# A change to a kernel

A Trainium2 kernel in raw Bass. Each change is traced through the code before it is run; then its result is given, and at the end why.

## The inputs

From the reference program:

~~~python
kernel_name = 'mk_macaron_d2_jaxref_r8_97e4b3'
~~~

The reference program's inputs, by name, type and shape:

~~~text
L0_attn_x: float32 [32, 256, 128]
L0_attn_time_decay: float32 [128]
L0_attn_time_mix_k: float32 [1, 1, 128]
L0_attn_time_mix_v: float32 [1, 1, 128]
L0_attn_time_mix_r: float32 [1, 1, 128]
L0_attn_Wk: float32 [128, 128]
L0_attn_Wv: float32 [128, 128]
L0_attn_Wr: float32 [128, 128]
L0_attn_Wo: float32 [128, 128]
L0_attn_ln_g: float32 [128]
L0_attn_ln_b: float32 [128]
L0_ffn_gate_w: float32 [128, 8]
L0_ffn_w1: float32 [8, 128, 512]
L0_ffn_w2: float32 [8, 512, 128]
L1_attn_Wq: float32 [128, 128]
L1_attn_Wk: float32 [128, 128]
L1_attn_Wv: float32 [128, 128]
L1_attn_Wo: float32 [128, 128]
L1_attn_Wig: float32 [128, 4]
L1_attn_big: float32 [4]
L1_attn_Wfg: float32 [128, 4]
L1_attn_bfg: float32 [4]
L1_attn_norm_w: float32 [4, 32]
L1_attn_Wdown: float32 [128, 128]
L1_ffn_w_gate: float32 [128, 8]
L1_ffn_w_g: float32 [8, 128, 176]
L1_ffn_w_u: float32 [8, 128, 176]
L1_ffn_w_d: float32 [8, 176, 128]
~~~

## The kernel

This version passes the check below. Parts that the changes do not touch are left out, as marked.

~~~python
import itertools
import math
from contextlib import ExitStack
import concourse.bass as bass
from concourse import mybir
F32 = mybir.dt.float32
F32R = mybir.dt.float32r
U32 = mybir.dt.uint32
I32 = mybir.dt.int32
BF16 = mybir.dt.bfloat16
ACT = mybir.ActivationFunctionType
ALU = mybir.AluOpType
AX = mybir.AxisListType
P = 128
B, T, C = 32, 256, 128
TP = T // P
NT = B * TP
E = 8
H0 = 512
HC = H0 // P
CAP = 2 * T // E
SLOTS = E * CAP
EP = E // 2
# ... lines 24 to 26 left out
NH, DH = 4, 32
# ... lines 28 to 35 left out
def need(eng, sem, value):
    if isinstance(value, int) and value <= 0:
        return
    eng.wait_ge(sem, value)
# ... lines 40 to 52 left out
class Layer:
    def stand(self, layer, run):
        self.layer, self.run, self.o = layer, run, run * B
# ... lines 56 to 58 left out
    def moments_next(self, dve, b, u):
        if self.has(b):
            self.sh.moments.moments_of(dve, self.layer + 1, b - self.o, u)
    def scale_next(self, pool, b, u):
        if self.has(b):
            self.sh.moments.scale(pool, self.layer + 1, b - self.o, u)
    def has(self, b):
        return not isinstance(b, int) or inside(b - self.o)
# ... lines 67 to 92 left out
class Shared:
    def __init__(self, nc, ctx, args):
# ... lines 95 to 98 left out
        self.ident = m.take("ident", [P, P])
# ... lines 100 to 106 left out
        self.psum = ctx.enter_context(nc.psum_tensor("banks", [P, 8, 512], F32))
        self.banks = [self.psum[:, i, :] for i in range(8)]
# ... lines 109 to 111 left out
        self.x_done = self.sem("x_done")
# ... lines 113 to 119 left out
    def constants(self, pool):
        nc = self.nc
        pool.memset(self.ident[:, :], 0.0).then_inc(self.consts, 1)
# ... lines 123 to 128 left out
        pool.affine_select(out=self.ident[:, :], in_=self.ident[:, :], compare_op=ALU.not_equal, fill=1.0,
# ... lines 130 to 132 left out
class Moments:
# ... lines 134 to 147 left out
    def moments_of(self, dve, layer, b, u):
# ... lines 149 to 152 left out
        self.take(dve, n, 1, b, slice(0, TP), u)
    def scale(self, pool, layer, b, u):
        if layer < len(LAYERS) and inside(b):
            self.rstd(pool, layer, b, 1, b, slice(0, TP), u)
    def moments_first(self, dve, between=None):
        for c in range(XC):
            dve.wait_ge(self.sh.x_loaded[c], 16)
            self.take(dve, FB * c, FB, FB * c, slice(0, FB * TP), c % 2)
# ... lines 161 to 164 left out
    def scale_first(self, pool):
        for c in range(XC):
            self.rstd(pool, 0, c, FB, FB * c, slice(0, FB * TP), c % 2)
# ... lines 168 to 176 left out
    def rstd(self, pool, layer, k, count, b, tiles, u):
        n, ch = layer * B + b, self.chains[layer]
        sm = self.small[:, u, :, tiles]
        flat = lambda t: t[:, bass.ds(b, count), :].rearrange("p a t -> p (a t)")
# ... lines 181 to 184 left out
        pool.tensor_tensor(flat(self.nm), mean, one, ALU.mult)
        ch.link(pool, pool.tensor_scalar(sm[:, 0, :], var, 1.0, EPS_LN, ALU.mult, ALU.add))
        if ch.per > 1:
# ... lines 188 to 192 left out
            i = pool.tensor_tensor(flat(self.rs), sm[:, 1, :], sm[:, 3, :], ALU.mult)
        else:
            i = pool.tensor_tensor(flat(self.rs), sm[:, 0, :], half, ALU.pow)
        ch.end()
        i.then_inc(self.scaled, count)
class Normed:
# ... lines 199 to 205 left out
    def gpsimd(self, pool, b, u, xn_free, other=0):
        apart(pool, self.sh.moments.scaled, self.layer * B + b - self.o + 1, self.sh.passed)
        xn_free()
        self.spread(pool, b, u, self.centred, self.done, other)
    def spread(self, pool, b, u, centred, done, other=0):
# ... lines 211 to 257 left out
class Top2(Layer):
# ... lines 259 to 262 left out
    RT = RB * TP
# ... lines 264 to 271 left out
    def __init__(self, sh, tag, w, dispatch, mem):
# ... lines 273 to 281 left out
        self.xT = f("xT", [P, 2, T])
# ... lines 283 to 285 left out
        self.wide = f("wide", [P, 2, RT, G])
# ... lines 287 to 300 left out
        self.pt, self.psc, self.prk = bk[0:2], bk[2:4], bk[4:6]
        self.pu, self.ph, self.py, self.px = (sh.psum[:, 0:2, :], sh.psum[:, 2:4, :]), bk[4], bk[5:7], bk[7]
# ... lines 303 to 318 left out
        before = self.ORDER[:self.ORDER.index((part, r))]
        return self.begun() + sum(self.LINKS[name] for name, _ in before) + link
    def begun(self, more=0):
        return (sum(self.LINKS[name] for name, _ in self.ORDER) + 1) * (self.run + more) + 1
    def stand(self, layer, run):
        self.layer, self.run, self.o = layer, run, run * B
        self.x0 = layer * B - self.o
        self.n0 = self.NBLK * run
    def turns(self, m, ring):
        return (self.NBLK - m + ring - 1) // ring
    def ring(self, i, u, k, ring):
        m = (u + k) % ring
        return m, self.run * self.turns(m, ring) + self.RING // ring * i + (u + k) // ring + 1
# ... lines 332 to 345 left out
    def tensor(self, pe):
        sh, w, d, ident, o = self.sh, self.w, self.dispatch, self.sh.ident, self.o
        G, RT = self.PAIRS, self.RT
        def turn(k):
            pe.wait_ge(self.normed, o + k + 1)
            need(pe, self.xT_done, o + k - 1)
            for t in range(TP):
                i = pe.transpose(self.pt[k % 2][:, t * P:(t + 1) * P], self.pay[:, TP * k + t, 0:C], ident[:, :])
            i.then_inc(self.xT_ready, 1)
        def score(k):
# ... lines 356 to 359 left out
            for t in range(TP):
                c = (TP * i + t) * E
                m = pe.matmul(self.psc[r % 2][:, c:c + E], self.xT[:, k % 2, t * P:(t + 1) * P], w.gate[:, :], start=True, stop=True)
            m.then_inc(self.scored, 1)
        def rank(r):
            n, u = self.ROUNDS * self.run + r, r % 2
# ... lines 366 to 387 left out
        def turn_in(i, u):
# ... lines 389 to 391 left out
            pe.transpose(self.px[:, 0:P], self.xs[:, m, 0:C], ident[:, :]).then_inc(self.x_ready, 1)
# ... lines 393 to 409 left out
        def turn_h(i, u):
            pe.wait_ge(self.h_done, self.count(i, u))
            need(pe, self.hlo_done, self.count(i, u, -1))
            for n, at in enumerate(self.CHUNKS):
                m = pe.transpose(self.ph[:, n * P:(n + 1) * P], self.h[:, u % 2, at:at + P], ident[:, :])
            m.then_inc(self.h_ready, 1)
        def down(i, u):
# ... lines 417 to 421 left out
            for n, (tile, at) in enumerate(((w.w[:, first:], a), (w.mixed, p), (w.w[:, first + 2 * C:], b))):
                k = slice(n * P, (n + 1) * P)
# ... lines 424 to 443 left out
    def scalar(self, act):
        o = self.o
        def xT(k):
            act.wait_ge(self.xT_ready, o + k + 1)
            need(act, self.scored, o + k - 1)
            act.activation(self.xT[:, k % 2, :], self.pt[k % 2][:, 0:T], ACT.Copy).then_inc(self.xT_done, 1)
        def gate_exp(r):
            n = self.ROUNDS * self.run + r
            act.wait_ge(self.route, self.mark(r, self.GAP))
            act.activation(self.tk[:, 3, :], self.tk[:, 2, :], ACT.Exp).then_inc(self.gexp_done, 1)
        self.sh.start(act, self.layer * B)
        for k in range(B):
            xT(k)
# ... lines 457 to 461 left out
        def xhi(i, u):
            act.wait_ge(self.x_ready, self.count(i, u))
            need(act, self.up_done, self.count(i, u, -2))
            act.activation(self.xhi[:, u % 2, :], self.px[:, 0:P], ACT.Copy).then_inc(self.xhi_done, 1)
# ... lines 466 to 469 left out
        def hhi(i, u):
            act.wait_ge(self.h_ready, self.count(i, u))
            need(act, self.down_done, self.count(i, u, -4))
            act.activation(self.hhi[:, u % 4, :], self.ph[:, 0:3 * P], ACT.Copy).then_inc(self.hhi_done, 1)
        def yev(i, u):
            act.wait_ge(self.down_done, self.count(i, u))
            need(act, self.y_done, self.count(i, u, -2))
            act.activation(self.yl[:, u % 2, :], self.py[u % 2][:, 0:C], ACT.Copy).then_inc(self.yev_done, 1)
# ... lines 478 to 489 left out
    def vector(self, dve):
# ... lines 491 to 507 left out
        def choose(r):
            n, u = self.ROUNDS * self.run + r, r % 2
            tk = lambda c: self.tk[:, c, :]
            sc = self.psc[u][:, 0:RT * E8].rearrange("p (t e) -> p t e", e=E8)
# ... lines 512 to 549 left out
        def page(r):
            n, u = self.ROUNDS * self.run + r, r % 2
# ... lines 552 to 555 left out
            wide = lambda t: t.unsqueeze(1).to_broadcast([P, RT, G])
# ... lines 557 to 573 left out
            at, more = self.wide[:, 0, :, :], self.wide[:, 1, :, :]
            link(dve.tensor_tensor(at, rk[:, 0:RT, :], wide(pg(8)), ALU.add), (r, self.RANK_READ))
            link(dve.tensor_tensor(more, at, wide(pg(9)), ALU.is_ge))
            link(dve.tensor_tensor(more, more, wide(pg(7)), ALU.mult))
# ... lines 578 to 614 left out
        def total(i, u):
            v, n = self.ring(i, u, -self.YR, self.YR)
            dve.wait_ge(self.yev_done, self.count(i, u))
            if self.block(i, u, -self.YR) or self.run:
# ... lines 619 to 632 left out
        def update(b):
            dve.wait_ge(sh.x_loaded[b // FB], 16 * (self.run + 2))
            x = sh.X[:, TP * b:TP * b + TP, :]
            dve.tensor_tensor(x, x, self.yin[:, TP * b:TP * b + TP, :], ALU.add).then_inc(sh.x_done, 1)
        for b in range(B):
            update(b)
            if b:
                self.moments_next(dve, o + b - 1, (b - 1) % 2)
        self.moments_next(dve, o + B - 1, 1)
    def gpsimd(self, pool):
# ... lines 643 to 645 left out
        for r in range(self.ROUNDS):
            n = self.ROUNDS * self.run + r
            pool.wait_ge(self.slot_done, n + 1)
            for t in range(r * self.RT, (r + 1) * self.RT):
                pool.indirect_dma_start(d.region[self.run], bass.IndirectOffsetOnAxis(ap=self.slot[:, t:t + 1], axis=0),
                                        self.pay[:, t, :], None).then_inc(self.sent, 16)
        def send(i, u):
# ... lines 653 to 655 left out
            pool.indirect_dma_start(d.y[self.run], bass.IndirectOffsetOnAxis(ap=at, axis=0), self.y[:, u % self.YR, :], None,
# ... lines 657 to 661 left out
        for b in range(B):
            self.scale_next(pool, self.o + b, b % 2)
    def sync(self, sp):
# ... lines 665 to 667 left out
        sp.wait_ge(self.sent, 16 * NT * (self.run + 1))
        def load(i, u):
            m = u % self.RING
            v, n = self.ring(i, u, -self.RING, self.YR)
            if self.block(i, u, -self.RING) or self.run:
                need(sp, self.y_sent[v], 16 * n)
            sp.dma_start(self.xs[:, m, :], d.region[self.run][bass.ds(P * (self.RING * i + u), P), :]).then_inc(self.xs_in[m], 16)
# ... lines 675 to 678 left out
        for m in range(self.YR):
            sp.wait_ge(self.y_sent[m], 16 * self.turns(m, self.YR) * (self.run + 1))
        rows = d.y[self.run].rearrange("(n p) c -> p n c", p=P)
        for c in range(XC):
            part = slice(c * NT // XC, (c + 1) * NT // XC)
# ... lines 684 to 710 left out
class Choice(Layer):
    GB = 4
    NGRP = B // GB
    GS = GB * CAP
    BH = B // 2
    def __init__(self, sh, tag, w, mem):
        self.sh, self.w = sh, w
        self.norm = Normed(sh, tag, mem)
        f = lambda n, s, d=F32: mem.take(f"{tag}_{n}", s, d)
        self.xT = f("xT", [P, 2, T])
        self.first_end = mem.at
        self.slot_token = f("slot_token", [P, B, EP])
        self.slot_weight = f("slot_weight", [P, B, EP])
        self.xhi = f("xhi", [P, 2, TP, C], F32R)
        self.xlo = f("xlo", [P, 2, TP, C], F32R)
        self.token_row = f("token_row", [P, 2, SLOTS])
        self.pick = f("pick", [P, TP, SLOTS], F32R)
        self.spread = f("spread", [P, 2, EP, T], F32R)
        self.yw = f("yw", [P, 2, EP * C])
        self.yhi = f("yhi", [P, 2, EP * C], F32R)
        self.ylo = f("ylo", [P, 2, EP * C], F32R)
        self.hhi = f("hhi", [P, 2, HC, self.GS], F32R)
        self.hlo = f("hlo", [P, 2, HC, self.GS], F32R)
        self.h = f("h", [P, 2, 2 * self.GS])
        self.big = mem.at
        self.xin_hi = f("xin_hi", [P, 2, self.GB, SLOTS], F32R)
        self.xin_lo = f("xin_lo", [P, 2, self.GB, SLOTS], F32R)
        at = mem.at
        self.yT = f("yT", [P, 2, self.GB, SLOTS])
        end = mem.at
        mem.at = at
        g = lambda n, s, d=F32: mem.take(f"{tag}_c_{n}", s, d)
        self.max = g("max", [P, NT])
        self.sum = g("sum", [P, NT])
        self.prob = g("prob", [P, TP, B, E])
        self.ranked = g("ranked", [P, 2, 2, T])
        self.best = g("best", [P, 2, CAP])
        self.best_at = g("best_at", [P, 2, CAP], U32)
        self.best_atf = g("best_atf", [P, 2, CAP])
        self.twice = g("twice", [P, 2, 2, 2, CAP])
        mem.at = max(end, mem.at)
        bk = sh.banks
        self.ph, self.py, self.pghi, self.pglo = bk[0:2], (bk[2], bk[7]), bk[3], bk[4]
        self.pback, self.psc, self.pxt = bk[5], bk[6], bk[7]
# ... lines 755 to 761 stand in the diff
        self.row_in = [s("token_row_in0"), s("token_row_in1")]
        self.pick_done, self.pick_used = s("pick_done"), s("pick_used")
        self.xa_done, self.xa_centred, self.xhi_done, self.xlo_done = s("xa_done"), s("xa_centred"), s("xhi_done"), s("xlo_done")
        self.gathered, self.xin_done = s("gathered"), s("xin_done")
# ... lines 766 to 772 stand in the diff
    def has_group(self, g):
        return not isinstance(g, int) or inside(g - self.o // self.GB, self.NGRP)
    def back(self, g, e):
        return self.GB * (g - 1) + (e - 1) // 2
    def late(self, g, e):
        return self.GB * (g - 1) + (e - 3) // 2
    def pfirst(self, u):
        return self.sh.banks[7][:, T:2 * T] if self.ahead else self.sh.banks[u][:, 0:T]
    def first_norm(self, pool, b, u):
        self.norm.gpsimd(pool, b, u, lambda: apart(pool, self.xT_ready, b - 1, self.sh.passed), self.o)
    def turn_first(self, pe, b, u):
        pe.wait_ge(self.norm.done, b + 1)
        need(pe, self.xT_done, b if self.ahead else b - 1)
        for t in range(TP):
            i = pe.transpose(self.pfirst(u)[:, t * P:(t + 1) * P], self.norm.xn[:, u, t, :], self.sh.ident[:, :])
        i.then_inc(self.xT_ready, 1)
    def first_xT(self, act, b, u):
        act.wait_ge(self.xT_ready, b + 1)
        need(act, self.scored, b - 1)
        act.activation(self.xT[:, u, :], self.pfirst(u), ACT.Copy).then_inc(self.xT_done, 1)
    def score(self, pe, b, u):
        pe.wait_ge(self.xT_done, b + 1)
        for t in range(TP):
            o = self.psc[:, bass.ds(t * B * E + (b - self.o) * E, E)]
            i = pe.matmul(o, self.xT[:, u, t * P:(t + 1) * P], self.w.gate[:, :], start=True, stop=True)
        i.then_inc(self.scored, 1)
# ... lines 799 to 805 stand in the diff
                    pe.transpose(self.pback[:, h * T + t * P:h * T + (t + 1) * P], src, ident[:, :]).then_inc(self.probT_ready, 1)
            for h in range(2):
                pe.wait_ge(self.twice_done, 2 * self.run + h + 1)
                for n in range(2):
                    src = self.twice[:, h, n, :, :].rearrange("p a j -> p (a j)")
                    i = pe.transpose(self.pxt[:, h * T + n * P:h * T + (n + 1) * P], src, ident[:, :])
                i.then_inc(self.slots_ready, 1)
        def gather(q, uq, gp, t, banks=None, free=0):
            hi, lo = banks or (self.pghi, self.pglo)
            pe.wait_ge(self.pick_done, TP * q + t + 1)
            if t == 0:
                pe.wait_ge(self.xlo_done, q + 1)
                need(pe, self.xin_done, q - free)
            pe.matmul(hi[:, :], self.xhi[:, uq, t, :], self.pick[:, t, :], start=(t == 0), stop=(t == TP - 1))
            i = pe.matmul(lo[:, :], self.xlo[:, uq, t, :], self.pick[:, t, :], start=(t == 0), stop=(t == TP - 1))
            i.then_inc(self.pick_used, 1)
        def up(g, gp, e):
            n = E * g + e
            if e == 0:
                pe.wait_ge(self.xin_done, self.GB * (g + 1))
            hi = self.xin_hi[:, gp, :, e * CAP:(e + 1) * CAP]
            lo = self.xin_lo[:, gp, :, e * CAP:(e + 1) * CAP]
            for c in range(HC):
                if c % 2 == 0:
                    need(pe, self.gelu_done, 2 * n + c // 2 - 1)
                o = self.ph[c // 2][:, (c % 2) * GS:(c % 2 + 1) * GS]
                k = slice(c * P, (c + 1) * P)
                pe.matmul(o, w.w1_hi[:, e, k], hi, start=True, stop=False)
                pe.matmul(o, w.w1_hi[:, e, k], lo, start=False, stop=False)
                i = pe.matmul(o, w.w1_lo[:, e, k], hi, start=False, stop=True)
                if c % 2:
                    i.then_inc(self.w1_done, 1)
        def down(g, e):
            n = E * g + e
            ue = e % 2
            pe.wait_ge(self.hlo_done, 2 * n + 2)
            need(pe, self.yev_done, n - 1)
            o = self.py[ue][:, 0:GS]
            for c in range(HC):
                pe.matmul(o, w.w2_hi[:, e, c, :], self.hhi[:, ue, c, :], start=(c == 0), stop=False)
                pe.matmul(o, w.w2_hi[:, e, c, :], self.hlo[:, ue, c, :], start=False, stop=False)
                i = pe.matmul(o, w.w2_lo[:, e, c, :], self.hhi[:, ue, c, :], start=False, stop=(c == HC - 1))
            i.then_inc(self.w2_done, 1)
        def turn(b, gp, bb):
            if bb == 0:
                pe.wait_ge(self.yev_done, 2 * (b + self.GB))
            need(pe, self.yw_done, b)
            for n in range(EP):
                i = pe.transpose(self.pback[:, n * P:(n + 1) * P], self.yT[:, gp, bb, n * P:(n + 1) * P], ident[:, :])
            i.then_inc(self.ytr_done, 1)
# ... lines 856 to 869 stand in the diff
                    up(g, gp, e)
                if e == 0 and self.has_group(g - 1):
                    down(g - 1, E - 1)
                if e and self.has_group(g):
# ... lines 874 to 879 stand in the diff
                    if self.has(self.late(g, e)):
                        scatter(self.late(g, e), ((e - 3) // 2) % 2)
        sh.start(pe, self.layer * B)
        pe.wait_ge(sh.consts, sh.N_CONSTS)
        pe.wait_ge(w.gate_in, 16)
        def first(b, u):
            if self.has(b + 1):
                self.turn_first(pe, b + 1, 1 - u)
            self.score(pe, b, u)
        if not self.ahead:
            self.turn_first(pe, self.o, 0)
            pipeline(pe, first, 0, B - 1, 2, B - 3, self.o)
        turn_choice()
        w.ready(pe)
        for q in range(self.GB):
            for t in range(TP):
                gather(self.o + q, q % 2, 0, t, self.first_banks[q % 2], 1 if q else 0)
        self.groups(pe, step)
    def scalar(self, act):
        GS = self.GS
        def gathered(q, gp, bb, banks=None):
            act.wait_ge(self.pick_used, TP * (q + 1))
            if bb == 0:
                need(act, self.w1_done, 4 * q - 16)
            hi, lo = banks or (self.pghi, self.pglo)
            act.activation(self.xin_hi[:, gp, bb, :], hi[:, :], ACT.Copy)
            act.activation(self.xin_lo[:, gp, bb, :], lo[:, :], ACT.Copy).then_inc(self.xin_done, 1)
        def gelu(g, e):
            n = E * g + e
            for c in range(2):
                act.wait_ge(self.w1_done, 2 * n + c + 1)
                need(act, self.hlo_done, 2 * n + c - 1)
                act.activation(self.h[:, c, :], self.ph[c][:, :], ACT.Gelu).then_inc(self.gelu_done, 1)
        def hhi(g, e):
            n = E * g + e
            need(act, self.w2_done, n - 1)
            for c in range(2):
                act.wait_ge(self.gelu_done, 2 * n + c + 1)
                o = self.hhi[:, e % 2, 2 * c:2 * c + 2, :].rearrange("p c s -> p (c s)")
                act.activation(o, self.h[:, c, :], ACT.Copy).then_inc(self.hhi_done, 1)
        def yev(g, gp, e):
            n = E * g + e
            act.wait_ge(self.w2_done, n + 1)
            if e == 0:
# ... lines 924 to 931 stand in the diff
                if e == 0 and self.has_group(g - 1):
                    yev(g - 1, 1 - gp, E - 1)
                if e and self.has_group(g):
                    yev(g, gp, e - 1)
                if e % 2 and self.has_group(g + 1):
                    gathered(self.GB * (g + 1) + e // 2, 1 - gp, e // 2)
# ... lines 938 to 946 stand in the diff
        self.groups(act, step)
    def vector(self, dve):
        sh, X = self.sh, self.sh.X
        def softmax():
            by = lambda t: t.rearrange("p (n e) -> p n e", e=E)
            prob = by(self.prob[:, :, :, :].rearrange("p t b e -> p (t b e)"))
# ... lines 953 to 966 stand in the diff
            def link(ins):
                k[0] += 1
                ins.then_inc(self.rank_steps, 1)
                need(dve, self.rank_steps, k[0] - 1)
            dve.wait_ge(self.probT_ready, 2 * TP * (self.run + 1))
            for h in range(2):
                link(dve.tensor_copy(self.ranked[:, h, 0, :], self.pback[:, h * T:(h + 1) * T]))
            for r in range(rounds):
                eight = slice(8 * r, 8 * r + 8)
                for h in range(2):
                    link(dve.max(self.best[:, h, eight], self.ranked[:, h, r % 2, :]))
                for h in range(2):
                    now, later = self.ranked[:, h, r % 2, :], self.ranked[:, h, 1 - r % 2, :]
                    i = dve.max_index(self.best_at[:, h, eight], self.best[:, h, eight], now)
                    if r < rounds - 1:
                        i = dve.match_replace(later, self.best[:, h, eight], now, -1.0)
                    link(i)
            dve.wait_ge(self.rank_steps, k[0])
            for h in range(2):
                wide = lambda t: t[:, h, :].unsqueeze(1).to_broadcast([P, 2, CAP])
                dve.tensor_copy(self.best_atf[:, h, :], self.best_at[:, h, :])
                dve.tensor_copy(self.twice[:, h, 0, :, :], wide(self.best_at))
                dve.tensor_scalar(self.twice[:, h, 1, :, :], wide(self.best), 0.5, None, ALU.mult).then_inc(self.twice_done, 1)
        def slots(h):
            dve.wait_ge(self.slots_ready, 2 * (self.run + 1))
            for n, dst in enumerate((self.slot_token, self.slot_weight)):
                src = self.pxt[:, h * T + n * P:h * T + (n + 1) * P].rearrange("p (b n a) -> p b n a", n=EP, a=2)
                for a in range(2):
                    i = dve.tensor_copy(dst[a * CAP:(a + 1) * CAP, h * self.BH:(h + 1) * self.BH, :],
                                        src[a * CAP:(a + 1) * CAP, :, :, a])
            i.then_inc(self.slots_done, 1)
        def xlo(q, uq):
            dve.wait_ge(self.xhi_done, q + 1)
            dve.tensor_tensor(self.xlo[:, uq, :, :], self.norm.xn[:, uq, :, :], self.xhi[:, uq, :, :].bitcast(F32),
                              ALU.subtract).then_inc(self.xlo_done, 1)
        def pick(q, uq, t):
            if t == 0:
                dve.wait_ge(self.row_in[uq], 8 * (q - uq) + 16)
            need(dve, self.pick_used, TP * q + t - 1)
            dve.tensor_scalar(self.pick[:, t, :], self.token_row[:, uq, :], sh.iota_part[:, t:t + 1], None,
                              ALU.is_equal).then_inc(self.pick_done, 1)
        def hlo(g, e):
            n = E * g + e
            for c in range(2):
                dve.wait_ge(self.hhi_done, 2 * n + c + 1)
                k = slice(2 * c, 2 * c + 2)
                flat = lambda t: t[:, e % 2, k, :].rearrange("p c s -> p (c s)")
                dve.tensor_tensor(flat(self.hlo), self.h[:, c, :], flat(self.hhi).bitcast(F32),
                                  ALU.subtract).then_inc(self.hlo_done, 1)
        def weigh(b, ub):
            dve.wait_ge(self.ytr_done, b + 1)
            need(dve, self.ylo_done, b - 1)
            wide = self.slot_weight[:, bass.ds(b - self.o, 1), :].rearrange("p a n -> p (a n)").unsqueeze(2).to_broadcast([P, EP, C])
            by = lambda t: t.rearrange("p (n c) -> p n c", c=C)
            dve.tensor_tensor(by(self.yw[:, ub, :]), by(self.pback[:, :]), wide, ALU.mult).then_inc(self.yw_done, 1)
        def ylo(b, ub):
            dve.wait_ge(self.yhi_done, b + 1)
            dve.tensor_tensor(self.ylo[:, ub, :], self.yw[:, ub, :], self.yhi[:, ub, :].bitcast(F32),
                              ALU.subtract).then_inc(self.ylo_done, 1)
        def spread(b, ub):
            need(dve, self.scattered, b - 1)
            for n in range(EP):
                at = self.slot_token[:, bass.ds(b - self.o, 1), n]
# ... lines 1030 to 1038 stand in the diff
                q = self.GB * (g + 1) + e // 2
                if self.has_group(g + 1):
                    if e % 2 == 0:
                        xlo(q, (e // 2) % 2)
                    pick(q, (e // 2) % 2, e % 2)
                if e % 2 == 0:
                    b = self.late(g, e + 1)
# ... lines 1046 to 1052 stand in the diff
                    b = self.back(g, e)
# ... lines 1054 to 1061 stand in the diff
        if self.layer and not self.ahead:
            pipeline(dve, norm, 0, B - 1, 2, B - 3, self.o)
        if not self.layer:
            sh.moments.moments_first(dve, lambda c: [norm(b, b % 2) for b in range(FB * c, FB * c + FB)])
        softmax()
        rank()
        for h in range(2):
            slots(h)
        for q in range(self.GB):
            xlo(self.o + q, q % 2)
            for t in range(TP):
                pick(self.o + q, q % 2, t)
        self.groups(dve, step)
    def gpsimd(self, pool):
        sh = self.sh
        def again(q, uq):
            apart(pool, self.xlo_done, q - 1, sh.passed)
            self.norm.spread(pool, q, uq, self.xa_centred, self.xa_done)
            apart(pool, self.pick_used, TP * (q - 1), sh.passed)
            apart(pool, self.xa_done, q + 1, sh.passed)
            pool.tensor_scalar(self.xhi[:, uq, :, :], self.norm.xn[:, uq, :, :], 1.0, 0.0, ALU.mult, ALU.add).then_inc(self.xhi_done, 1)
        def yhi(b, ub):
            apart(pool, self.scattered, b - 1, sh.passed)
            apart(pool, self.yw_done, b + 1, sh.passed)
            pool.tensor_scalar(self.yhi[:, ub, :], self.yw[:, ub, :], 1.0, 0.0, ALU.mult, ALU.add).then_inc(self.yhi_done, 1)
        def step(g, gp):
            for e in range(1, E, 2):
                q = self.GB * (g + 1) + e // 2 + 1
                if self.has(q) and self.has_group(g + 1):
                    again(q, (e // 2 + 1) % 2)
# ... lines 1092 to 1098 stand in the diff
        for q in range(self.GB + 1):
            again(self.o + q, q % 2)
        self.groups(pool, step)
    def sync(self, sp):
        for h in range(2):
            sp.wait_ge(self.twice_done, 2 * self.run + h + 1)
            dst = self.token_dram[h * self.BH:(h + 1) * self.BH, :].rearrange("b (e j) -> (b e) j", e=E)
            sp.dma_start(dst, self.best_atf[:, h, :]).then_inc(self.tokens_stored, 16)
        sp.wait_ge(self.tokens_stored, 32 * (self.run + 1))
        def row(q, uq):
            need(sp, self.pick_done, TP * (q - 1))
            sp.dma_start(self.token_row[:, uq, :], self.token_dram[bass.ds(q - self.o, 1), :].to_broadcast([P, SLOTS])).then_inc(self.row_in[uq], 16)
        pipeline(sp, row, 0, B - 1, 2, B - 3, self.o)
class ChoiceWeights:
    def __init__(self, sh, mem):
        self.sh = sh
        self.w1_hi, self.w1_lo = (mem.take(f"ec_w1_{x}", [P, E, H0], F32R) for x in ("hi", "lo"))
        self.w2_hi, self.w2_lo = (mem.take(f"ec_w2_{x}", [P, E, HC, C], F32R) for x in ("hi", "lo"))
        self.gate = mem.take("ec_gate", [P, E])
        self.gate_in = sh.sem("ec_gate_in")
        self.split = None
        one = lambda t: t[:, :, :].rearrange("p e h -> p (e h)")
        two = lambda t: t[:, :, :, :].rearrange("p e k c -> p (e k c)")
        self.parts = [(one(self.w1_hi), one(self.w1_lo), "ec_w1"), (two(self.w2_hi), two(self.w2_lo), "ec_w2")]
    def sync(self, sp):
        sp.dma_start(self.gate[:, :], self.sh.args["ec_gate"]).then_inc(self.gate_in, 16)
        self.split.sync(sp)
    def ready(self, pe):
        self.split.ready(pe)
class Rwkv(Layer):
    COLS = ("decay", "mix_k", "mix_v", "mix_r", "ln_g", "ln_b")
    def __init__(self, sh, tag, mem):
        self.sh = sh
        self.norm = Normed(sh, tag, mem)
        f = lambda n, s, d=F32: mem.take(f"{tag}_{n}", s, d)
        self.cols = f("cols", [P, len(self.COLS)])
        self.rest = f("one_minus_mix", [P, 3])
        self.td = f("decay_exp", [P, 1])
        self.w = f("w", [P, 4, C])
        self.now = f("w_now", [P, 3, C])
        self.before = f("w_before", [P, 3, C])
# ... lines 1140 to 1150 left out
        self.z_done, self.out_done = s("z_done"), s("out_done")
# ... lines 1152 to 1161 left out
    def tensor(self, pe):
        sh, ident = self.sh, self.sh.ident
        def turn(b, u):
# ... lines 1165 to 1168 left out
            for t in range(TP):
                i = pe.transpose(self.px[:, t * P:(t + 1) * P], self.norm.xn[:, u, t, :], ident[:, :])
            i.then_inc(self.xT_ready, 1)
        def project(b, u):
# ... lines 1173 to 1175 left out
            for n, (o, done) in enumerate(((self.pkv[u][:, 0:T], None), (self.pkv[u][:, T:2 * T], self.kv_done),
                                           (self.pr[u][:, 0:T], self.r_done))):
                pe.matmul(o, self.now[:, n, :], self.x1[:, u, 1:T + 1], start=True, stop=False)
# ... lines 1179 to 1181 left out
        def out(b, u):
            pe.wait_ge(self.z_done, b + 1)
            need(pe, sh.x_done, self.x0 + b - 1)
            for t in range(TP):
                i = pe.matmul(self.po[u][:, t * C:(t + 1) * C], self.z[:, u, t * P:(t + 1) * P], self.w[:, 3, :],
                              start=True, stop=True)
            i.then_inc(self.out_done, 1)
# ... lines 1189 to 1205 left out
    def scalar(self, act):
# ... lines 1207 to 1211 left out
        def exps(b, u):
            act.wait_ge(self.kv_done, b + 1)
            need(act, self.scans_done, b - 1)
            act.activation(self.ek[:, u, :], self.pkv[u][:, 0:T], ACT.Exp).then_inc(self.ek_done, 1)
            act.wait_ge(self.r_done, b + 1)
            need(act, self.er1_done, b - 1)
            act.activation(self.er[:, u, :], self.pr[u][:, 0:T], ACT.Exp, scale=-1.0).then_inc(self.er_done, 1)
# ... lines 1219 to 1227 left out
        act.activation(self.td[:, :], self.cols[:, 0:1], ACT.Exp).then_inc(self.setup, 1)
# ... lines 1229 to 1231 left out
    def vector(self, dve):
        sh, X = self.sh, self.sh.X
        def mix(b, u):
# ... lines 1235 to 1247 left out
            need(dve, self.out_done, b - 1)
            dve.tensor_tensor(self.z[:, u, :], self.num[:, u, :], self.over[:, u, :], ALU.mult).then_inc(self.z_done, 1)
        def update(b, u):
            dve.wait_ge(self.out_done, b + 1)
            x = X[:, bass.ds(TP * b, TP), :]
            dve.tensor_tensor(x, x, self.po[u][:, 0:TP * C].rearrange("p (t c) -> p t c", t=TP), ALU.add).then_inc(sh.x_done, 1)
        def step(s, u):
            self.moments_next(dve, s - 2, u)
            if inside(s):
                mix(s, u)
            if inside(s - 1):
                update(s - 1, 1 - u)
# ... lines 1260 to 1266 left out
        for n in range(3):
            dve.tensor_scalar(self.now[:, n, :], self.w[:, n, :], self.cols[:, 1 + n:2 + n], None, ALU.mult).then_inc(self.setup, 1)
            dve.tensor_scalar(self.before[:, n, :], self.w[:, n, :], self.rest[:, n:n + 1], None, ALU.mult).then_inc(self.setup, 1)
        self.steps(dve, step)
    def gpsimd(self, pool):
# ... lines 1272 to 1277 left out
        def step(s, u):
# ... lines 1279 to 1282 left out
            self.scale_next(pool, s - 2, u)
# ... lines 1284 to 1289 left out
class Mlstm(Layer):
    TRI = T + P
    SERIES = 8
    def __init__(self, sh, tag, mem):
# ... lines 1294 to 1303 left out
        self.xT = f("xT", [P, 2, T])
# ... lines 1305 to 1312 left out
        self.r_cum, self.r_a, self.r_run, self.r_negrun, self.r_m, self.r_em = (
            g("row_" + n, [P, T]) for n in ("cum", "a", "run", "negrun", "m", "em"))
# ... lines 1315 to 1345 left out
        self.hn_done, self.hg_done, self.hT_ready, self.hT_done, self.out_done = (
            s("hn_done"), s("hg_done"), s("hT_ready"), s("hT_done"), s("out_done"))
# ... lines 1348 to 1367 left out
    def tensor(self, pe):
        sh, ident = self.sh, self.sh.ident
        def turn_first(b, u):
            pe.wait_ge(self.norm.done, b + 1)
            need(pe, self.xT_done, b - 1)
            for t in range(TP):
                i = pe.transpose(self.ps[u][:, t * P:(t + 1) * P], self.norm.xn[:, u, t, :], ident[:, :])
            i.then_inc(self.xT_ready, 1)
        def score(b, u):
# ... lines 1377 to 1379 left out
            for t in range(TP):
                o = self.pq[:, bass.ds(t * B * 2 * NH + b * 2 * NH, 2 * NH)]
                i = pe.matmul(o, self.xT[:, u, t * P:(t + 1) * P], self.wgate[:, :], start=True, stop=True)
            i.then_inc(self.scored, 1)
        def turn_gates():
            pe.wait_ge(self.gates, self.GATE_STEPS)
            for n, src in enumerate((self.g_lf, self.g_ig)):
                for t in range(TP):
                    i = pe.transpose(self.pvo[:, (TP * n + t) * P:(TP * n + t + 1) * P], src[:, t, :], ident[:, :])
# ... lines 1389 to 1391 left out
            for n, src in enumerate((self.r_a, self.r_em)):
                for t in range(TP):
                    i = pe.transpose(self.pav[:, (TP * n + t) * P:(TP * n + t + 1) * P], src[:, t * P:(t + 1) * P], ident[:, :])
            i.then_inc(self.cols_ready, 1)
        def turn(b, u):
            pe.wait_ge(self.xa_done, b + 1)
            need(pe, sh.x_done, self.x0 + b - 3)
            for t in range(TP):
                i = pe.transpose(self.pm[:, t * P:(t + 1) * P], self.norm.xn[:, u, t, :], ident[:, :])
            i.then_inc(self.yT_ready, 1)
        def project_qk(b, u):
            pe.wait_ge(self.yT_done, b + 1)
            need(pe, self.qk_done, b)
            pe.matmul(self.pq[:, 0:T], self.wq[:, :], self.xT[:, u, :], start=True, stop=True)
            pe.matmul(self.pq[:, T:2 * T], self.wk[:, :], self.xT[:, u, :], start=True, stop=True).then_inc(self.qk_ready, 1)
        def project_vo(b, u, t):
            need(pe, self.vo_done, b)
            i = pe.matmul(self.pvo[:, t * 2 * C:(t + 1) * 2 * C], self.xT[:, u, t * P:(t + 1) * P], self.wvo[:, :],
# ... lines 1410 to 1431 left out
        def turn_back(b, u, newest):
# ... lines 1433 to 1435 left out
            for t in range(TP):
                i = pe.transpose(self.pm[:, t * P:(t + 1) * P], self.hg[:, u, t, :], ident[:, :])
            i.then_inc(self.hT_ready, 1)
        def out(b, u):
            pe.wait_ge(self.hT_done, b + 1)
            for t in range(TP):
                i = pe.matmul(self.pm[:, t * C:(t + 1) * C], self.hT[:, u, t * P:(t + 1) * P], self.wd[:, :],
                              start=True, stop=True)
            i.then_inc(self.out_done, 1)
# ... lines 1445 to 1472 left out
    def scalar(self, act):
        def xT(b, u):
            act.wait_ge(self.xT_ready, b + 1)
            need(act, self.scored, b - 1)
            act.activation(self.xT[:, u, :], self.ps[u][:, 0:T], ACT.Copy).then_inc(self.xT_done, 1)
        def x2T(b, u):
            act.wait_ge(self.yT_ready, b + 1)
            need(act, self.vo_ready, b - 1)
            act.activation(self.xT[:, u, :], self.pm[:, 0:T], ACT.Copy).then_inc(self.yT_done, 1)
        def qk(b, u):
            act.wait_ge(self.qk_ready, b + 1)
            need(act, self.s_done, NH * (b - 1))
            act.activation(self.qs[:, u, :], self.pq[:, 0:T], ACT.Copy, scale=float(DH) ** -0.5)
            for h in range(NH):
                k = slice(DH * h, DH * h + DH)
                i = act.activation(self.ks[k, u, h, :], self.pq[k, T:2 * T], ACT.Copy)
            i.then_inc(self.qk_done, 1)
        def vo(b, u):
# ... lines 1491 to 1494 left out
            act.activation(self.vx[:, u, :, :, 0:DH], src[:, :, 0:C].rearrange("p t (h d) -> p t h d", h=NH), ACT.Copy)
            act.activation(self.th[:, u, :, :], src[:, :, C:2 * C], ACT.Tanh, scale=0.5).then_inc(self.vo_done, 1)
        def decay_later(b, u):
            act.wait_ge(self.row_in[u], 8 * (b - u) + 16)
            need(act, self.ct_done, NH * (b - 1))
            for h in range(NH):
                act.activation(self.logd[:, u, h, P:T], self.run_row[:, u, h, P:T], ACT.Exp,
                               bias=self.aT[:, 0, bass.ds(NH * b + h, 1)])
        def decay(b, u):
            act.wait_ge(self.logd_done, b + 1)
            d = self.logd[:, u, :, :].rearrange("p h (c n) -> p h c n", n=P)[:, :, 0:3:2, :]
            act.activation(d, d, ACT.Exp).then_inc(self.d_done, 1)
        def avc(b, u):
# ... lines 1508 to 1510 left out
            act.activation(self.av[:, u, :, :].rearrange("p a d -> p (a d)"), self.pav[:, 0:n], ACT.Copy).then_inc(self.avc_done, 1)
# ... lines 1512 to 1515 left out
        def hT(b, u):
            act.wait_ge(self.hT_ready, b + 1)
            need(act, self.out_done, b - 1)
            act.activation(self.hT[:, u, :], self.pm[:, 0:T], ACT.Copy).then_inc(self.hT_done, 1)
# ... lines 1520 to 1537 left out
        pipeline(act, xT, 0, B - 1, 2, B - 3)
# ... lines 1539 to 1541 left out
        act.activation(self.g_e[:, :, :], self.g_abs[:, :, :], ACT.Exp, scale=-1.0).then_inc(self.table_done, 1)
        act.wait_ge(self.rows, 5)
        act.activation(self.r_em[:, :], self.r_m[:, :], ACT.Exp, scale=-1.0).then_inc(self.table_done, 1)
# ... lines 1545 to 1551 left out
    def vector(self, dve):
        sh, X = self.sh, self.sh.X
        def gate_math():
# ... lines 1555 to 1560 left out
            wide = self.bias[:, :].unsqueeze(1).to_broadcast([P, NT, 2 * NH])
            link(dve.tensor_tensor(self.raw[:, :, :], self.pq[:, :].rearrange("p (n g) -> p n g", g=2 * NH), wide, ALU.add))
# ... lines 1563 to 1566 left out
            flat = lambda t: t[:, :, :].rearrange("p t n -> p (t n)")
            fg, e, s, s2, acc, acc2 = (flat(t) for t in (self.g_fg, self.g_e, self.g_s, self.g_s2, self.g_acc, self.g_acc2))
            link(dve.scalar_tensor_tensor(out=flat(self.g_abs), in0=fg, scalar=-1.0, in1=fg, op0=ALU.mult, op1=ALU.max))
            dve.wait_ge(self.table_done, 2)
            dve.tensor_scalar(flat(self.g_neg), fg, 0.0, None, ALU.min)
# ... lines 1572 to 1582 left out
            link(dve.scalar_tensor_tensor(out=flat(self.g_lf), in0=b, scalar=-2.0, in1=flat(self.g_neg), op0=ALU.mult, op1=ALU.add))
            assert k[0] == self.GATE_STEPS, k
        def row_math():
# ... lines 1586 to 1598 left out
            flat = lambda t: t[:, :, :].rearrange("p t n -> p (t n)")
            dve.tensor_copy(flat(self.aT), self.pav[:, 0:T])
            dve.tensor_copy(flat(self.emT), self.pav[:, T:2 * T])
# ... lines 1602 to 1621 left out
        def heads(b, u):
# ... lines 1623 to 1626 left out
            wide = lambda t: t.unsqueeze(2).to_broadcast([P, TP * NH, DH])
# ... lines 1628 to 1635 left out
            ch.link(dve, dve.tensor_tensor(by(self.hv), self.av[:, u, :, 0:DH], wide(n8[:, u, 1, :]), ALU.mult))
# ... lines 1637 to 1642 left out
        def gate_out(b, u):
            dve.wait_ge(self.hn_done, b + 1)
            need(dve, self.hT_ready, b - 1)
            flat = lambda t: t[:, u, :, :].rearrange("p t c -> p (t c)")
            dve.scalar_tensor_tensor(out=flat(self.hg), in0=flat(self.th), scalar=1.0, in1=flat(self.hn), op0=ALU.add,
                                     op1=ALU.mult).then_inc(self.hg_done, 1)
        def update(b):
            dve.wait_ge(self.out_done, b + 1)
            x = X[:, bass.ds(TP * b, TP), :]
            dve.tensor_tensor(x, x, self.pm[:, 0:TP * C].rearrange("p (t c) -> p t c", t=TP), ALU.add).then_inc(sh.x_done, 1)
        def step(s, u):
# ... lines 1654 to 1661 left out
            self.moments_next(dve, s - 3, 1 - u)
            if inside(s - 2):
                update(s - 2)
# ... lines 1665 to 1676 left out
        self.moments_next(dve, B - 1, 1)
    def gpsimd(self, pool):
        sh = self.sh
        def again(b, u):
            apart(pool, self.yT_ready, b - 1, sh.passed)
            self.norm.spread(pool, b, u, self.xa_centred, self.xa_done)
        by = lambda t, u: t[:, u, :, :].rearrange("p t (h d) -> p (t h) d", d=DH)
        wide = lambda t: t.unsqueeze(2).to_broadcast([P, TP * NH, DH])
        def centre(b, u):
# ... lines 1686 to 1690 left out
            pool.tensor_tensor(by(self.d, u), by(self.hv, u), wide(n8[:, u, 4, :]), ALU.add).then_inc(self.cen_done, 1)
        def scale(b, u):
# ... lines 1693 to 1699 left out
            pool.tensor_tensor(by(self.hn, u), by(self.d, u), wide(n8[:, u, 5, :]), ALU.mult).then_inc(self.hn_done, 1)
        def step(s, u):
# ... lines 1702 to 1707 left out
            self.scale_next(pool, s - 3, 1 - u)
# ... lines 1709 to 1717 left out
        self.scale_next(pool, B - 1, 1)
class Split:
    def __init__(self, sh, tag, parts, stage_mem, after):
        self.sh, self.parts, self.after = sh, parts, after
# ... lines 1722 to 1731 left out
    def scalar(self, act):
        act.wait_ge(self.loaded, 16 * len(self.parts))
        for (hi, _, _), st in zip(self.parts, self.stage):
            act.activation(hi, st, ACT.Copy).then_inc(self.hi, 1)
# ... lines 1736 to 1749 left out
def build(nc, args, out):
    with ExitStack() as ctx:
# ... lines 1752 to 1759 left out
        for n, kind in enumerate(LAYERS):
# ... lines 1761 to 1768 left out
            elif kind == "top2":
# ... lines 1770 to 1775 left out
            elif kind == "rwkv":
                mem.at = first["choice"].first_end if "choice" in first else above
                layer = Rwkv(sh, "rwkv", mem)
            elif kind == "mlstm":
# ... lines 1780 to 1783 left out
        def stand(n):
            layer, place, run = layers[n]
# ... lines 1786 to 1788 left out
            layer.stand(place, run)
# ... lines 1790 to 1792 left out
        def _(sp):
            part = [slice(c * NT // XC, (c + 1) * NT // XC) for c in range(XC)]
# ... lines 1795 to 1867 left out
~~~

## The check

Each version is built for the chip and then run in the instruction-level simulator with its race detector on. The run must end, and the outputs must be finite and agree with the reference within bounds. A version can fail by a data race, a semaphore race, a deadlock, NaN or inf, wrong values, a read of memory that it has not written, or a refusal by the build. The simulator fills memory that was never written with NaN and refuses most reads of bytes that still belong to an earlier tile.

## Change 1, to the kernel above

~~~diff
--- before.py
+++ after.py
@@ -755,7 +755,7 @@
         self.first_banks = ((self.pghi, self.pglo), bk[0:2])
         s = lambda n: sh.sem(f"{tag}_{n}")
         self.xT_ready, self.xT_done, self.scored = s("xT_ready"), s("xT_done"), s("scored")
-        self.soft, self.exp_done, self.prob_done = s("softmax_steps"), s("exp_done"), s("prob_done")
+        self.soft = s("softmax_steps")
         self.probT_ready, self.rank_steps, self.twice_done = s("probT_ready"), s("rank_steps"), s("twice_done")
         self.slots_ready, self.slots_done = s("slots_ready"), s("slots_done")
         self.tokens_stored = s("tokens_stored")
@@ -766,7 +766,7 @@
         self.w1_done, self.gelu_done, self.hhi_done, self.hlo_done = s("w1_done"), s("gelu_done"), s("hhi_done"), s("hlo_done")
         self.w2_done, self.yev_done, self.ytr_done = s("w2_done"), s("yev_done"), s("ytr_done")
         self.yw_done, self.yhi_done, self.ylo_done, self.spread_done = s("yw_done"), s("yhi_done"), s("ylo_done"), s("spread_done")
-        self.scattered = s("scattered")
+        self.scattered, self.out_done, self.turned = s("scattered"), s("out_done"), s("turned_out")
         self.token_dram = sh.nc.dram_tensor(f"{tag}_tokens", [B, SLOTS], F32).ap()
     def groups(self, eng, step):
         pipeline(eng, step, 0, self.NGRP + 1, 2, self.NGRP - 3, self.o // self.GB)
@@ -799,7 +799,7 @@
     def tensor(self, pe):
         sh, w, ident, GS = self.sh, self.w, self.sh.ident, self.GS
         def turn_choice():
-            pe.wait_ge(self.prob_done, self.run + 1)
+            pe.wait_ge(self.soft, 6 * self.run + 6)
             for h in range(2):
                 for t in range(TP):
                     src = self.prob[:, t, h * self.BH:(h + 1) * self.BH, :].rearrange("p b e -> p (b e)")
@@ -856,14 +856,18 @@
         def scatter(b, ub):
             pe.wait_ge(self.ylo_done, b + 1)
             pe.wait_ge(self.spread_done, b + 1)
+            need(pe, self.out_done, b)
+            for n in range(EP):
+                k = slice(n * C, (n + 1) * C)
+                pe.matmul(self.psc[:, 0:T], self.yhi[:, ub, k], self.spread[:, ub, n, :], start=(n == 0), stop=False)
+                i = pe.matmul(self.psc[:, 0:T], self.ylo[:, ub, k], self.spread[:, ub, n, :], start=False, stop=(n == EP - 1))
+            i.then_inc(self.scattered, 1)
+        def turn_out(b, ub):
+            pe.wait_ge(self.out_done, b + 1)
             need(pe, sh.x_done, self.x0 + b)
             for t in range(TP):
-                o = self.psc[:, t * C:(t + 1) * C]
-                for n in range(EP):
-                    sp = self.spread[:, ub, n, t * P:(t + 1) * P]
-                    pe.matmul(o, sp, self.yhi[:, ub, n * C:(n + 1) * C], start=(n == 0), stop=False)
-                    i = pe.matmul(o, sp, self.ylo[:, ub, n * C:(n + 1) * C], start=False, stop=(n == EP - 1))
-            i.then_inc(self.scattered, 1)
+                i = pe.transpose(self.psc[:, T + t * C:T + (t + 1) * C], self.xT[:, ub, t * P:(t + 1) * P], ident[:, :])
+            i.then_inc(self.turned, 1)
         def step(g, gp):
             for e in range(E):
                 if self.has_group(g):
@@ -874,6 +878,9 @@
                     down(g, e - 1)
                 if self.has_group(g + 1):
                     gather(self.GB * (g + 1) + e // 2, (e // 2) % 2, 1 - gp, e % 2)
+                now = self.GB * (g - 1) + e // 2 - 2
+                if e % 2 == 0 and self.has(now):
+                    turn_out(now, (e // 2) % 2)
                 if e % 2:
                     if self.has(self.back(g, e)):
                         turn(self.back(g, e), 1 - gp, (e - 1) // 2)
@@ -924,8 +931,15 @@
                 need(act, self.ytr_done, self.GB * (g - 1))
             src = self.py[e % 2][:, 0:GS].rearrange("p (b j) -> p b j", b=self.GB)
             act.activation(self.yT[:, gp, :, e * CAP:(e + 1) * CAP], src, ACT.Copy).then_inc(self.yev_done, 1)
+        def out(b, ub):
+            act.wait_ge(self.scattered, b + 1)
+            need(act, self.turned, b - 1)
+            act.activation(self.xT[:, ub, :], self.psc[:, 0:T], ACT.Copy).then_inc(self.out_done, 1)
         def step(g, gp):
             for e in range(E):
+                now = self.GB * (g - 1) + e // 2 - 2
+                if e % 2 == 0 and self.has(now):
+                    out(now, (e // 2) % 2)
                 if self.has_group(g):
                     gelu(g, e)
                     hhi(g, e)
@@ -938,9 +952,9 @@
         self.sh.start(act, self.layer * B)
         if not self.ahead:
             pipeline(act, lambda b, u: self.first_xT(act, b, u), 0, B - 1, 2, B - 3, self.o)
-        act.wait_ge(self.soft, 4 * self.run + 2)
+        act.wait_ge(self.soft, 6 * self.run + 2)
         flat = lambda t: t[:, :, :, :].rearrange("p t b e -> p (t b e)")
-        act.activation(flat(self.prob), flat(self.prob), ACT.Exp).then_inc(self.exp_done, 1)
+        act.activation(flat(self.prob), flat(self.prob), ACT.Exp).then_inc(self.soft, 1)
         self.w.split.scalar_once(act)
         for q in range(self.GB):
             gathered(self.o + q, 0, q, self.first_banks[q % 2])
@@ -953,14 +967,14 @@
             wide = lambda t: t[:, :].unsqueeze(2).to_broadcast([P, NT, E])
             dve.wait_ge(self.scored, self.o + B)
             dve.tensor_reduce(self.max[:, :], by(self.psc[:, :]), AX.X, ALU.max).then_inc(self.soft, 1)
-            dve.wait_ge(self.soft, 4 * self.run + 1)
+            dve.wait_ge(self.soft, 6 * self.run + 1)
             dve.tensor_tensor(prob, by(self.psc[:, :]), wide(self.max), ALU.subtract).then_inc(self.soft, 1)
-            dve.wait_ge(self.exp_done, self.run + 1)
+            dve.wait_ge(self.soft, 6 * self.run + 3)
             dve.tensor_reduce(self.sum[:, :], prob, AX.X, ALU.add).then_inc(self.soft, 1)
-            dve.wait_ge(self.soft, 4 * self.run + 3)
+            dve.wait_ge(self.soft, 6 * self.run + 4)
             dve.reciprocal(self.max[:, :], self.sum[:, :]).then_inc(self.soft, 1)
-            dve.wait_ge(self.soft, 4 * self.run + 4)
-            dve.tensor_tensor(prob, prob, wide(self.max), ALU.mult).then_inc(self.prob_done, 1)
+            dve.wait_ge(self.soft, 6 * self.run + 5)
+            dve.tensor_tensor(prob, prob, wide(self.max), ALU.mult).then_inc(self.soft, 1)
         def rank():
             rounds = CAP // 8
             k = [2 * (1 + 2 * rounds) * self.run]
@@ -1030,9 +1044,9 @@
                 i = dve.tensor_scalar(self.spread[:, ub, n, :], sh.iota_tok[:, :], at, None, ALU.is_equal)
             i.then_inc(self.spread_done, 1)
         def update(b):
-            dve.wait_ge(self.scattered, b + 1)
+            dve.wait_ge(self.turned, b + 1)
             x = X[:, bass.ds(TP * (b - self.o), TP), :]
-            dve.tensor_tensor(x, x, self.psc[:, 0:TP * C].rearrange("p (t c) -> p t c", t=TP),
+            dve.tensor_tensor(x, x, self.psc[:, T:2 * T].rearrange("p (t c) -> p t c", t=TP),
                               ALU.add).then_inc(sh.x_done, 1)
         def step(g, gp):
             for e in range(E):
@@ -1046,7 +1060,7 @@
                     if self.has(b):
                         ub = ((e - 2) // 2) % 2
                         ylo(b, ub)
-                    self.moments_next(dve, self.GB * (g - 1) + (e - 4) // 2, ((e - 4) // 2) % 2)
+                    self.moments_next(dve, self.GB * (g - 1) + (e - 6) // 2, ((e - 6) // 2) % 2)
                 if self.has_group(g):
                     hlo(g, e)
                 if e % 2:
@@ -1054,8 +1068,9 @@
                     if self.has(b):
                         weigh(b, ((e - 1) // 2) % 2)
                         spread(b, ((e - 1) // 2) % 2)
-                    if self.has(self.late(g, e)):
-                        update(self.late(g, e))
+                    now = self.GB * (g - 1) + e // 2 - 2
+                    if self.has(now):
+                        update(now)
         sh.start(dve, self.layer * B)
         dve.wait_ge(sh.consts, sh.N_CONSTS)
         norm = lambda b, u: self.norm.vector(dve, b, u, lambda: apart(dve, self.xT_ready, b - 1, sh.passed))
@@ -1092,7 +1107,7 @@
                 b = self.back(g, e)
                 if self.has(b):
                     yhi(b, ((e - 1) // 2) % 2)
-                self.scale_next(pool, self.GB * (g - 1) + (e - 5) // 2, ((e - 5) // 2) % 2)
+                self.scale_next(pool, self.GB * (g - 1) + (e - 7) // 2, ((e - 7) // 2) % 2)
         sh.start(pool, self.layer * B)
         self.w.split.rest_once(pool)
         pool.wait_ge(self.xT_ready, self.o + B)
~~~

### Trace

1. Hunks in order.
- Semaphore lists: `exp_done` and `prob_done` go; `out_done` and `turned` come. The count is unchanged.
- `turn_choice`: waits `soft` at 6·run+6.
- `scatter`: now gives [C, T] in `psc[:, 0:T]` (bank 6), and waits `out_done` instead of `x_done`.
- New `turn_out`: transposes `xT[:, ub]` into `psc[:, T:2T]` (bank 6 again), increments `turned`.
- PE `step`: calls `turn_out(now)` at even e.
- ACT: new `out` copies `psc[:, 0:T]` to `xT`; called at the head of even e.
- ACT and DVE softmax: `soft` counts six per run.
- DVE `update`: waits `turned`, reads `psc[:, T:2 * T]`, and moves to `now`.
- `moments_next` and `scale_next`: shifted by one batch.

2. Does a `soft` wait admit two different increments? For run 0: DVE max gives 1. DVE waits 1, and the subtract gives 2. ACT waits 2, and the Exp gives 3. DVE waits 3, and the sum gives 4; it waits 4, reciprocal gives 5; it waits 5, the product gives 6. PE waits 6. Run 1 starts at 7 after `scored`. Each increment follows a wait for its predecessor, so two incrementing engines do no harm. Every printed `4 * self.run` became `6 * self.run`.

3. Operands. `pe.matmul(self.psc[:, 0:T], self.yhi[:, ub, k], self.spread[:, ub, n, :], ...)`: stationary is [128 slots, 128 C], moving is [128 slots, 256], output is [128, 256] fp32, 1 KiB within one bank. Both inputs are F32R. The result is the transpose of the old one. `turn_out` takes a 128×128 F32 block of `xT` and the F32 `ident`, so its output is [tokens, C] in columns 256 to 511. `update` reads those 256 columns as (t c). Shapes and values agree.

4. Accumulation bits. `start=(n == 0)` clears bank 6, including the upper half. By the Trainium skill's PSUM page this clears bits and not data, so transposed data waiting there survives. The eight matmuls of a group are consecutive on PE, with no transpose inside. `stop` falls on the last ylo matmul. No open sum is cut.

5. Batch indices, with base = 4(g-1). PE: e=0 `turn_out(base-2)`; e=1 `scatter(base-1)`; e=2 `turn_out(base-1)`; e=3 `scatter(base)`; e=4 `turn_out(base)`; e=5 `scatter(base+1)`; e=6 `turn_out(base+1)`; e=7 `scatter(base+2)`. ACT's `out` uses the same `now` at the same even e. DVE updates that batch at the following odd e. First batch, 0: g=1, scatter e=3, turn e=4, update e=5. Last batch, 31: g=9, scatter e=1, turn e=2, update e=3; g=9 is `NGRP + 1`, the last trip, as `B - 1` is for the choice layer's other pipelines. Parity: e//2-2 has the parity of e//2, so `ub` matches the batch.

6. Moments. `update(base)` at e=5, `moments_next(base)` at e=6 from (6-6)//2, `scale_next(base)` at e=7. Batch 31: moments g=9 e=4, scale g=9 e=5. At e=0 the moments index is base-3, updated at e=7 of the preceding g (1 + base-4). Every batch is covered after its update.

7. Deadlock? `out(b)` waits `scattered` b+1, issued by PE one e earlier, and `turned` b-1, from `turn_out(b-2)`. `turn_out(b)` waits `out_done` b+1, which ACT issues at the head of the same e, before its GELU, and `x_done` x0+b, from `update(b-1)` at DVE's preceding e. That update waits `turned` b, from a PE instruction two e earlier. `scatter(b)` waits `out_done` b, already seen by `turn_out(b-1)`. All waits point backwards; no cycle.

8. Is `xT` free? The last first-phase reader is `score`. `softmax` waits all of `scored`, and the DVE chain reaches `spread_done`, then `scattered`, then `out`. Reuse of a slot waits `need(act, self.turned, b - 1)`, that is, `turn_out(b-2)` on the same slot. Data for `turn_out` is written by `out` and awaited through `out_done`. The allocation already existed, so space does not grow.

9. Bytes of `psc`. Lower half: `scatter(b)` overwrites what `out(b-1)` read, closed by `need(pe, self.out_done, b)`. Upper half: `turn_out(b)` overwrites what `update(b-1)` read, closed by `need(pe, sh.x_done, self.x0 + b)`. Byte by byte, the halves are ordered.

10. Are the halves ordered against each other, both being bank 6 on all partitions? The skill's PSUM page says any two of PE, ACT and DVE on one bank and quadrant at once collide, even at disjoint columns. `scatter` used to hold `need(pe, sh.x_done, self.x0 + b)`; now only `turn_out` does.
Take base+0 and base+1. PE at e=4 does `turn_out(base)`, then at e=5 `turn(base+2)` and `scatter(base+1)`. DVE at e=5 does `weigh(base+2)`, `spread(base+2)`, `update(base)`, the last reading bank 6.
What does `scatter(base+1)` wait for from DVE? `ylo(base+1)`, at e=4, and `spread(base+1)`, at e=3. Earlier PE waits at e=5 reach `hlo(g,4)` and `pick` of e=5, both ahead of `update(base)`. `turn(base+2)` needs `yw_done` for base+1. None reaches `update(base)`.
In the other direction, `update(base)` waits `turned` for base and follows `weigh(base+2)`, which waits for `turn(base+2)`, directly before the scatter. Nothing makes it await the scatter. So a PE write of `psc[:, 0:T]` and a DVE read of `psc[:, T:2T]` are unordered in one bank.

11. A second pair: ACT `out(base+1)` at e=6 waits only `scattered` and `turned` for base, while `update(base)` may still be reading. Two readers of one bank also collide. `out` against `turn_out` is ordered by `out_done`.

12. How close in time? After `turn(base+2)`, PE runs eight 256-column matmuls, while DVE runs `weigh`, four 256-column compares, then `update`. The scatter may finish first on some trips; then `out(base+1)` tends to start near the update. An actual meeting is possible, not certain; a check by ordering would find the pair on every schedule. The printed code elsewhere keeps whole-bank order: `slots` waits for both halves of `pxt` before reading either, and `up` guards each `ph` bank by `gelu_done`.

13. Weighing: values, counts, indices, memory and waits for `soft` all close. The one open fault is bank 6, shared by halves whose accesses are ordered only within each half. The forecast is a PSUM bank conflict, first between `scatter(b+1)` or `out(b+1)` and `update(b)`. The remaining doubt is whether disjoint columns of one bank are counted when the accesses do not actually meet in time.

Verdict before the run: it fails with a data race (chance of passing: 40 in 100).

### Result

The version failed with a data race.

~~~text
PsumBankConflict: PSUM bank conflict (core 0): DVE READ(banks) and the earlier PE WRITE(banks) both use PSUM bank 6, partitions 0-31, and nothing orders them: the earlier instruction is PE instruction #534 and engine DVE is only synchronized with PE instructions through #526.
Prior Instruction I-1260 :  PE Matmult out=[dt.float32@banks_set+3072:[[4096, 128], [1, 256]]] in=[dt.float32r@choice_spread_82_set+1792:[[2048, 128], [1, 256]], dt.float32r@choice_ylo_85_set+896:[[1024, 128], [1, 128]]] start_tensor_calc=False stop_tensor_calc=True tile_size=(128, 128) tile_position=(0, 0)  update:S[choice_scattered]++1
Current Instruction I-14910 : DVE TensorTensor wait:S[choice_turned_out]>=1 out=[dt.float32@X_49_set:[[8192, 128], [1, 256]]] in=[dt.float32@X_49_set:[[8192, 128], [1, 256]], dt.float32@banks_set+3328:[[4096, 128], [1, 256]]] op=AluOpType.add  update:S[x_done]++1
~~~

## Trying a fix

Step 10 found it: PE #534 is the last ylo matmul of `scatter(1)`; DVE's I-14910 is `update(0)`, whose `turned` wait covers PE only through #526. Restoring the `x_done` wait in `scatter` also orders step 11's later `out`, whereas guarding `out` alone leaves this pair.

~~~diff
--- before.py
+++ after.py
@@ -858,4 +858,5 @@
             pe.wait_ge(self.spread_done, b + 1)
             need(pe, self.out_done, b)
+            need(pe, sh.x_done, self.x0 + b)
             for n in range(EP):
                 k = slice(n * C, (n + 1) * C)
~~~

`scatter(b)` now follows `update(b-1)`, and `out(b)` follows that scatter, so bank 6 passes through scatter, out, turn and update in order. The new wait is for DVE's update in the same e; that update needs `turn_out` and `turn`, both earlier on PE, so no cycle appears. No count or space changes. The left-out step lines and a fault behind this first one remain a modest risk. Chance of passing: 88 in 100.

The patched version passed the check.

The run confirms that restoring `x_done` in `scatter` settles the conflict; the patched version was not run on a chip. This cures the fault and keeps the transposed result, giving up overlap between a scatter and the preceding update. The `x_done` wait in `turn_out` is now implied. In the cause, "whose `turned` wait covers PE only through #526" is false: that wait reaches `turn_out(0)`; #526 is likely the last transpose of `turn(2)`, met through `weigh(2)`.

## Why change 1 failed

The deciding rule, in message and skill alike, goes by the bank within a 32-partition quadrant, not by the columns. Before the change, `need(pe, sh.x_done, self.x0 + b)` in `scatter` held the write back until the preceding update had read.

On a chip the Trainium skill's PSUM page gives PE write with DVE read of one bank and quadrant as PSUM_COLLISION, status 1004, with wrong data. Whether these two meet in time is not run.

The trace in hindsight. Step 10 decided it and holds: with base 0 its pair is the reported one. Step 11 is off in one detail: by `need(act, self.turned, b - 1)`, `out(base+1)` waits for `turn_out(base-1)`, as step 7 counts it, and not for that of base, which its `scattered` wait covers; its pair stands all the same.

That second pair is not in the message; the patched version lacks it, because `out` waits for a `scatter` that now waits for `x_done`. The doubt in step 13 is settled for the checker: disjoint columns of one bank count, with only missing order required. Step 12's timing remains an estimate. Step 5 leaned on the unprinted `pipeline` and `inside`.

To carry over. When a change puts a second buffer into a PSUM bank, or moves a wait between the bank's users, check that every pair of accesses by two engines to the same 32-partition quadrant of that bank is ordered, reads included, not only those sharing bytes.
